# A change to a kernel

A Trainium2 kernel in raw Bass. Each change is traced through the code before it is run; then its result is given, and at the end why.

## The inputs

The reference program's inputs, by name, type and shape:

~~~text
x: float32 [64, 128, 256]
ctx_1024: float32 [64, 128, 256]
L0_xattn_W_q: float32 [256, 256]
L0_xattn_b_q: float32 [256]
L0_xattn_W_k: float32 [256, 256]
L0_xattn_b_k: float32 [256]
L0_xattn_W_v: float32 [256, 256]
L0_xattn_b_v: float32 [256]
L0_xattn_W_out: float32 [256, 256]
L0_xattn_b_out: float32 [256]
L0_ffn_W1: float32 [8, 256, 1024]
L0_ffn_b1: float32 [8, 1024]
L0_ffn_W2: float32 [8, 512, 256]
L0_ffn_b2: float32 [8, 256]
L0_ffn_Wr: float32 [256, 8]
L0_ffn_br: float32 [8]
~~~

## The kernel

This version passes the check below. Parts that the changes do not touch are left out, as marked.

~~~python
import math
from contextlib import ExitStack
import concourse.bass as bass
from concourse import mybir
F32 = mybir.dt.float32
F32R = mybir.dt.float32r
BF16 = mybir.dt.bfloat16
I32 = mybir.dt.int32
U32 = mybir.dt.uint32
ALU = mybir.AluOpType
ACT = mybir.ActivationFunctionType
AX_X = mybir.AxisListType.X
P = 128
D = 256
KC = D // P
H = 16
DH = D // H
# ... lines 18 to 20 left out
FC = F // P
EPS = 1e-5
SCALE = DH ** -0.5
GB = 4
LB = 8
HC = 4
NCH = H // HC
ROW = 272
TOK, GATE = D, D + 1
EB = 2 * P
# ... lines 31 to 36 left out
def sizes(NB):
    T = NB * P
# ... lines 39 to 41 left out
def moe_layer(nc, x, ctxT, wqT, wkT, wvT, woT, bo, w1, b1, w2, b2, br, cst, out):
    NB = x.shape[0]
    T, REG, NT = sizes(NB)
# ... lines 45 to 53 left out
    def real(t):
        return 0 <= t < NB
    def count(t, per=1, done=None):
        return t * per + (per if done is None else done)
    def groups(t, per=1):
        return (t // GB + 1) * per
# ... lines 60 to 77 left out
    with ExitStack() as ctx:
# ... lines 79 to 90 left out
        bank = [ctx.enter_context(nc.psum_tensor(f"bank{i}", [P, 512], F32)) for i in range(8)]
# ... lines 92 to 108 left out
        ident = consts[:, C_ID:C_ID + P]
# ... lines 110 to 148 left out
        xr = sb("rows", [P, LB, ROW], F32)
        nT = sb("xn2_T", [P, KC, P], F32)
# ... lines 151 to 174 left out
        s_vm = sem("v_proj_done"); s_v = sem("v_done")
        s_s = sem("scores_done"); s_mx = sem("max_done"); s_nmh = sem("max_hi_done"); s_nm = sem("minus_max_done")
        s_mt = sem("max_T_done"); s_mT = sem("max_T_copied"); s_mrow = [sem(f"max_rows_loaded{i}") for i in range(2)]
        s_st = sem("scoresT_done"); s_exp = sem("exp_done"); s_pv = sem("pv_done"); s_ct = sem("ctx_by_token_done")
        s_rs = sem("recip_done"); s_cn = sem("ctx_norm_done"); s_cT = sem("ctx_norm_T_done")
        s_ch = sem("ctx_hi_done"); s_cl = sem("ctx_lo_done"); s_out = sem("out_proj_done")
        s_xb = sem("xres_bo_done"); s_x2 = sem("x2_done"); s_x2d = [sem(f"x2_stored{i}") for i in range(2)]
        s_st2 = sem("ln2_stats_done"); s_mv2 = sem("ln2_mv_done"); s_ve2 = sem("ln2_ve_done")
        s_rs2 = sem("ln2_rstd_done"); s_n2 = sem("ln2_done")
        s_t3 = sem("xn2_T_done"); s_nT = sem("xn2_T_copied"); s_lg = sem("logits_done"); s_lgt = sem("logits_copied")
# ... lines 185 to 187 left out
        s_rk = sem("rank_done"); s_tp = sem("rank_read"); s_dsel = sem("dest_sel_done"); s_dstf = sem("dest_f_done")
# ... lines 189 to 227 left out
        def _(sp):
# ... lines 229 to 236 left out
            def before():
# ... lines 238 to 244 left out
                for dst, b in ((bob, bo), (brb, br)):
                    sp.dma_start(dst[:], b.rearrange("(o n) -> o n", o=1).to_broadcast([P, b.shape[0]])).then_inc(s_w, 16)
# ... lines 247 to 249 left out
            def slot(t):
                if real(t - 3):
                    sp.wait_ge(s_x2, count(t - 3))
# ... lines 253 to 314 left out
        def _(pe):
            mm = nc.tensor.matmul
            def split3(dst, a_hi, a_lo, b_hi, b_lo):
                n = len(a_hi)
                for c in range(n):
                    mm(dst, a_hi[c], b_hi[c], start=(c == 0), stop=False)
                    mm(dst, a_hi[c], b_lo[c], start=False, stop=False)
                    last = mm(dst, a_lo[c], b_hi[c], start=False, stop=(c == n - 1))
                return last
            def to_T(t, bk):
                pe.wait_ge(s_xn, count(t))
                for c in range(KC):
                    last = nc.tensor.transpose(bk[:, c * P:(c + 1) * P], xn[:, t % LB, c * P:(c + 1) * P], ident)
                last.then_inc(s_xT, 1)
            def qk_proj(g, o, bk):
                par = g % 2
                if o == 0:
                    pe.wait_ge(s_xl, GB * (g + 1))
                if o == 2:
                    pe.wait_ge(s_clo, KC * (g + 1))
                w, c0, src = (0 if o < 2 else 1), (o % 2) * P, (0 if o < 2 else KC)
                split3(bk[:, :],
                       [w_hi[w][:, c, c0:c0 + P] for c in range(KC)], [w_lo[w][:, c, c0:c0 + P] for c in range(KC)],
                       [t_hi[:, par, src + c, :] for c in range(KC)], [t_lo[:, par, src + c, :] for c in range(KC)]
                       ).then_inc(s_qk, 1)
            def v_proj(t, bk):
                q, par = t % GB, (t // GB) % 2
                pe.wait_ge(s_clo, KC * (t // GB + 1))
                sl = slice(q * P, (q + 1) * P)
                split3(bk[:, 0:D],
                       [t_hi[:, par, KC + c, sl] for c in range(KC)], [t_lo[:, par, KC + c, sl] for c in range(KC)],
                       [w_hi[2][:, c, :] for c in range(KC)], [w_lo[2][:, c, :] for c in range(KC)]
                       ).then_inc(s_vm, 1)
            def scores(t):
                g, par, sl = t // GB, (t // GB) % 2, slice((t % GB) * P, (t % GB + 1) * P)
                q_T = (qT0[:, g % 3, sl], qT1[:, g % 2, sl])
                if t % GB == 0:
                    pe.wait_ge(s_ev, GB * (t // GB + 1))
                if real(t - 2):
                    pe.wait_ge(s_exp, count(t - 2, NCH))
                for c in range(KC):
                    for b in range(NCH):
                        rows = slice(32 * b, 32 * (b + 1))
                        last = mm(bank[b][:, c * 2 * P:(c + 1) * 2 * P].rearrange("p (e n) -> p e n", e=2),
                                  q_T[c][rows, :], kT[rows, par, c, :, sl], start=True, stop=True)
                        if c == KC - 1:
                            last.then_inc(s_s, 1)
            def scores_T(t):
                g, par, sl = t // GB, (t // GB) % 2, slice((t % GB) * P, (t % GB + 1) * P)
                q_T = (qT0[:, g % 3, sl], qT1[:, g % 2, sl])
                pe.wait_ge(s_mrow[t % 2], pairs(t, 32))
                if real(t + 1):
                    pe.wait_ge(s_mx, count(t + 1, NCH))
                else:
                    pe.wait_ge(s_exp, count(t - 1, NCH))
                for b in range(NCH):
                    mm(bank[b][:, :], ones_bf[32 * b:32 * b + 2, :], nmr[32 * b:32 * b + 2, t % 2, :], start=True, stop=False)
                for r in range(HC):
                    c, e = r // 2, r % 2
                    for b in range(NCH):
                        rows = slice(32 * b, 32 * (b + 1))
                        last = mm(bank[b][:, r * P:(r + 1) * P], kT[rows, par, c, e, sl], q_T[c][rows, :],
                                  start=False, stop=(r == HC - 1))
                        if r == HC - 1:
                            last.then_inc(s_st, 1)
            def pv(t, b):
                pe.wait_ge(s_exp, count(t, NCH, b + 1))
                if b == 0:
                    pe.wait_ge(s_v, count(t))
                    if t == 0:
                        pe.wait_ge(s_bo, 1)
                    if real(t - 1):
                        pe.wait_ge(s_ct, count(t - 1))
                    if real(t - 3):
                        pe.wait_ge(s_lgt, count(t - 3))
                    if t % GB == 0 and real(t - 8):
                        pe.wait_ge(s_tp, groups(t - 8))
                    if t == EARLY + 4:
                        pe.wait_ge(s_cr, 1)
                for r in range(HC):
                    last = mm(bank[4][32 * r:32 * r + 32, b * P:(b + 1) * P], va[:, t % LB, HC * b + r, :],
                              pT[:, b, r * P:(r + 1) * P], start=True, stop=True)
                last.then_inc(s_pv, 1)
            def before():
                pe.wait_ge(s_const, 16)
                for q in range(GB):
                    to_T(q, bank[q])
                pe.wait_ge(s_wl, 2)
                for o in range(4):
                    qk_proj(0, o, bank[4 + o])
                for q in range(GB):
                    pe.wait_ge(s_xl, q + 1)
                    to_T(GB + q, bank[q])
                pe.wait_ge(s_wl, 4)
                for q in range(GB):
                    pe.wait_ge(s_ev, q + 1)
                    v_proj(q, bank[4 + q])
# ... lines 412 to 427 stand in the diff
                if real(t - 3):
                    pe.wait_ge(s_cl, count(t - 3))
                    pe.wait_ge(s_v, min(t + 4, NB))
                    split3(bank[7][:, 0:D], [ch[:, c, :] for c in range(KC)], [cl[:, c, :] for c in range(KC)],
                           [w_hi[3][:, c, :] for c in range(KC)], [w_lo[3][:, c, :] for c in range(KC)]
                           ).then_inc(s_out, 1)
            def ranks_and_logits(t):
                q = t % GB
                if q == 1 and real(t - 9):
                    pe.wait_ge(s_carry, groups(t - 9, GB + 1))
                    pe.wait_ge(s_ct, min(t - 1, NB))
                    if real(t - 4):
                        pe.wait_ge(s_nT, count(t - 4))
                    if t - 9 in (EARLY - GB, NB - GB):
                        mm(bank[4][:, CN:CN + E], ones_bf[:], cm[:, GB, :], start=True, stop=True).then_inc(s_cnt, 1)
                    mm(bank[4][:, RK:RK + GB * E], tri_bf[:], mask[:].rearrange("p b e -> p (b e)"), start=True, stop=False)
                    mm(bank[4][:, RK:RK + GB * E], ones_bf[:], cm[:, 0:GB, :].rearrange("p b e -> p (b e)"),
# ... lines 445 to 450 stand in the diff
            def keep_warm(n):
                for _ in range(n):
                    mm(bank[6][:, 0:D], w_hi[3][:, 0, 0:P], w_hi[3][:, 0, :], start=True, stop=True)
            def slot(t):
                q, g = t % GB, t // GB + 1
                if real(t):
                    scores(t)
                if t == 0:
                    to_T(LB, bank[6])
                    pe.wait_ge(s_bvr, 1)
                    for c in range(KC):
                        last = mm(bank[4][:, 0:D], ct[:, c].rearrange("p t m -> p (t m)"), w_in[:, 3, c, :],
                                  start=(c == 0), stop=(c == KC - 1))
                    last.then_inc(s_bvo, 1)
                    pe.wait_ge(s_set, 1)
                    pe.wait_ge(s_ones, 1)
                squares(t)
                if real(GB * g):
                    if real(t - 1):
                        pe.wait_ge(s_mT, count(t - 1))
                    qk_proj(g, q, bank[5])
                out_proj(t)
                ranks_and_logits(t)
                if 60 <= t <= NB:
                    keep_warm(8)
                if real(t - 1):
                    scores_T(t - 1)
                if real(t + 4):
                    if real(t - 3):
                        pe.wait_ge(s_x2, count(t - 3))
                    else:
                        pe.wait_ge(s_v, t + 4)
                    v_proj(t + 4, bank[7])
                if real(t):
                    pe.wait_ge(s_nm, count(t))
                    pe.wait_ge(s_ev, min(GB + t + 1, NB))
                    nc.tensor.transpose(bank[5][0:2 * H, 0:P // 2].bitcast(BF16),
                                        nm[:].rearrange("p t h -> p (t h)"), id_bf[:]).then_inc(s_mt, 1)
                if 60 <= t <= NB:
                    keep_warm(5)
                if real(t - 1):
                    pv(t - 1, 0)
                    pv(t - 1, 1)
                if real(t + 9):
                    pe.wait_ge(s_xl, t + 9)
                    to_T(t + 9, bank[6])
                if real(t - 1):
                    pv(t - 1, 2)
                    pv(t - 1, 3)
            def rows_T(i, u):
                pe.wait_ge(s_ld[u % 2], upto2(i, u))
                if has(i, u - 1):
                    pe.wait_ge(s_bl, upto(i, u - 1))
                for c in range(KC):
                    for t in range(ET):
                        last = nc.tensor.transpose(bank[5][:, c * EB + t * P:c * EB + (t + 1) * P],
                                                   xb[:, u % 2, t, c * P:(c + 1) * P], ident)
                last.then_inc(s_bT, 1)
            def up(i, u, bk, half, side):
                k = u % 2
                for m in range(HM):
                    at = side * F + (HM * half + m) * P
                    dst = bk[:, m * EB:(m + 1) * EB]
                    for c in range(KC):
                        mm(dst, w1h[k][:, c, at:at + P], xh[:, k, c, :], start=(c == 0), stop=False)
                        mm(dst, w1h[k][:, c, at:at + P], xl[:, k, c, :], start=False, stop=False)
                        last = mm(dst, w1l[k][:, c, at:at + P], xh[:, k, c, :], start=False, stop=(c == KC - 1))
                return last
            def down(i, u, e):
                pe.wait_ge(s_al, upto(i, u, 2))
                for t in range(ET):
                    if has(i, u - 1):
                        pe.wait_ge(s_yg, upto(i, u - 1, ET, t + 1))
                    dst = bank[6 + t][:, 0:D]
                    for c in range(FC):
                        h, l = (a[:, u % 2, c, t * P:(t + 1) * P] for a in (ah, al))
                        at = e * (FC * D) + c * D
                        mm(dst, h, w2h[:, bass.ds(at, D)], start=(c == 0), stop=False)
                        mm(dst, h, w2l[:, bass.ds(at, D)], start=False, stop=False)
                        last = mm(dst, l, w2h[:, bass.ds(at, D)], start=False, stop=(c == FC - 1))
                    last.then_inc(s_y, 1)
            def expert(i, u):
                return pe.value_load(tab[0:1, 0, bass.ds(blk(i, u), 1)], min_val=0, max_val=E - 1)
            def up_half(i, u, half):
                if half == 0:
                    pe.wait_ge(s_bl, upto(i, u))
                    pe.wait_ge(s_w1l, upto(i, u, KC))
                if has(i, u - 1):
                    pe.wait_ge(s_sa, upto(i, u - 1, FC, HM * (half + 1)))
                up(i, u, bank[2 * half], half, 0).then_inc(s_a, 1)
                if has(i, u - 1):
                    pe.wait_ge(s_ac, upto(i, u - 1, FC, HM * (half + 1)))
                up(i, u, bank[2 * half + 1], half, 1).then_inc(s_g, 1)
            def expert_slot(i, u, between=None):
                up_half(i, u, 0)
                if has(i, u + 1):
                    rows_T(i, u + 1)
                if between is not None:
                    ranks_and_logits(between)
                up_half(i, u, 1)
                if has(i, u - 1):
                    if isinstance(i, int) and blk(i, u) == 1:
                        pe.wait_ge(s_w2l, E // 2)
                        pe.wait_ge(s_w2lp, E)
                        pe.wait_ge(s_x2, NB)
                    down(i, u - 1, expert(i, u - 1))
            def last(i, u):
                down(i, u - 1, expert(i, u - 1))
            before()
            for t in range(NB + 1):
                slot(t)
                if t == 56:
                    pe.wait_ge(s_b1l, 16)
                    pe.wait_ge(s_xl, NB)
                    nc.tensor.transpose(bank[6][:, 0:E * 2 * FC], b1r[:], ident[0:E * 2 * FC, 0:E * 2 * FC]).then_inc(s_b1t, 1)
                if t == NB - 1:
                    pe.wait_ge(s_mT, NB)
                    rows_T(0, 0)
            for k in range(GB + 1):
                if k == 0:
                    keep_warm(8)
                squares(NB + 1 + k)
                out_proj(NB + 1 + k)
                expert_slot(k // U, k % U, NB + 1 + k)
            turns(pe, expert_slot, GB + 1)
            last(NTURN - 1, NT - U * (NTURN - 1))
        @block.scalar
        def _(act):
            def xT_hi(t, bk):
                q, par = t % GB, (t // GB) % 2
                act.wait_ge(s_xT, count(t))
                if q == 0 and real(t - LB):
                    act.wait_ge(s_qk, GB * (t // GB - 1))
                nc.scalar.activation(t_hi[:, par, 0:KC, q * P:(q + 1) * P],
                                     bk[:, 0:D].rearrange("p (c n) -> p c n", c=KC), ACT.Copy).then_inc(s_xh, 1)
            def ctx_hi(g, c):
                act.wait_ge(s_ldc[g % 2], (g // 2 + 1) * 16)
                act.wait_ge(s_vm, GB * (g - 1))
                nc.scalar.activation(t_hi[:, g % 2, KC + c, :], c_in[:, g % 2, c, :], ACT.Copy).then_inc(s_chi, 1)
            def qk_out(g, o, bk):
                par, c = g % 2, o % 2
                act.wait_ge(s_qk, GB * g + o + 1)
                if o == 0 and g >= 3:
                    act.wait_ge(s_st, GB * (g - 2) * NCH)
                if o > 0 and g >= 2:
                    act.wait_ge(s_st, GB * (g - 1) * NCH)
                if o < 2:
                    dst = qT0[:, g % 3, :] if o == 0 else qT1[:, g % 2, :]
                    nc.scalar.activation(dst, bk[:, :], ACT.Identity, bias=bqc[:, c:c + 1]).then_inc(s_ev, 1)
                else:
                    for e in range(2):
                        last = nc.scalar.activation(kT[:, par, c, e, :], bk[:, :], ACT.Identity,
                                                    bias=bke[:, c, e:e + 1], scale=consts[:, C_PAR + e:C_PAR + e + 1])
                    last.then_inc(s_ev, 1)
            def v_rows(t, bk):
                act.wait_ge(s_vm, count(t))
                if real(t - LB):
                    act.wait_ge(s_pv, count(t - LB, NCH))
                nc.scalar.activation(va[:, t % LB, :, 0:DH], bk[:, 0:D].rearrange("p (h d) -> p h d", h=H),
                                     ACT.Copy).then_inc(s_v, 1)
            def ln1_norm(t):
                k, h = (t // 2) % 2, t % 2
                act.wait_ge(s_rs1, pairs(t))
                if real(t - LB):
                    act.wait_ge(s_xT, count(t - LB))
                nc.scalar.activation(xn[:, t % LB, :], x_in[:, t % LB, :], ACT.Identity,
                                     bias=nb1[:, k, h:h + 1], scale=rs1[:, k, h:h + 1]).then_inc(s_xn, 1)
            def exps(t, b):
                act.wait_ge(s_st, count(t, NCH, b + 1))
                if real(t - 1):
                    act.wait_ge(s_pv, count(t - 1, NCH, b + 1))
                nc.scalar.activation(pT[:, b, :], bank[b][:, :], ACT.Exp, scale=SCALE).then_inc(s_exp, 1)
            def w_part_hi(n):
                act.wait_ge(s_wn[n], 16)
                nc.scalar.activation(w_hi[n], w_in[:, n], ACT.Copy).then_inc(s_wh, 1)
            def before():
                for n, w in enumerate((wqT, wkT, wvT, woT)):
                    act.dma_start(w_in[:, n], w.rearrange("(c p) n -> p c n", p=P)).then_inc(s_wn[n], 16)
                ln1_norm(0)
                ln1_norm(1)
                w_part_hi(0)
                ln1_norm(2)
                ln1_norm(3)
                w_part_hi(1)
                for q in range(GB):
                    xT_hi(q, bank[q])
                w_part_hi(2)
                ln1_norm(4)
                ln1_norm(5)
                w_part_hi(3)
                ln1_norm(6)
                ln1_norm(7)
                act.wait_ge(s_bke, 1)
                for o in range(4):
                    qk_out(0, o, bank[4 + o])
                for q in range(GB):
                    xT_hi(GB + q, bank[q])
                act.wait_ge(s_ones, 1)
                for q in range(GB):
                    v_rows(q, bank[4 + q])
                ln1_norm(LB)
                xT_hi(LB, bank[6])
                ln1_norm(LB + 1)
                act.wait_ge(s_chi, 2 * KC)
            def rows(t):
                act.wait_ge(s_rs2, count(t - 4))
                if real(t - 4 - LB):
                    act.wait_ge(s_free, count(t - 4 - LB))
                nc.scalar.activation(xr[:, (t - 4) % LB, 0:D], x2[:, t % 2, :], ACT.Identity,
# ... lines 660 to 672 stand in the diff
                    act.wait_ge(s_gd, groups(t - 8))
                    nc.scalar.activation(ge[:], gd[:], ACT.Exp).then_inc(s_ge, 1)
                if 60 <= t < 64:
                    w2_hi(2 * (t - 60))
                    w2_hi(2 * (t - 60) + 1)
                if t == NB - 1:
                    w1_hi(0, 0)
                if t == NB:
                    x_hi(0, 0)
                if real(t - 1):
                    for b in range(NCH):
                        exps(t - 1, b)
                if real(t):
                    act.wait_ge(s_mt, count(t))
                    if real(t - 2):
                        act.wait_ge(s_mrow[t % 2], pairs(t - 2, 32))
                    nc.scalar.activation(nmT[:, t % 2, :], bank[5][0:2 * H, 0:P // 2].bitcast(BF16),
                                         ACT.Copy).then_inc(s_mT, 1)
                if real(t - 2):
                    act.wait_ge(s_cT, count(t - 2))
                    if real(t - 3):
                        act.wait_ge(s_out, count(t - 3))
                    nc.scalar.activation(ch[:], cT[:], ACT.Copy).then_inc(s_ch, 1)
                if real(t + 4):
                    v_rows(t + 4, bank[7])
                if real(t + 9):
# ... lines 699 to 704 stand in the diff
                act.wait_ge(s_w2[e], 16)
                if e == 0:
                    act.wait_ge(s_vm, NB)
                sl = slice(e * FC * D, (e + 1) * FC * D)
                nc.scalar.activation(w2h[:, sl], w2l[:, sl].bitcast(F32), ACT.Copy).then_inc(s_w2h, 1)
            def w1_hi(i, u):
                if has(i, u - 2):
                    act.wait_ge(s_g, upto(i, u - 2, 2))
                for c in range(KC):
                    act.wait_ge(s_w1[u % 2][c], upto2(i, u))
                    nc.scalar.activation(w1h[u % 2][:, c, :], w1r[u % 2][:, c, :], ACT.Copy).then_inc(s_w1h, 1)
            def x_hi(i, u):
                act.wait_ge(s_bT, upto(i, u))
                if has(i, u - 2):
                    act.wait_ge(s_g, upto(i, u - 2, 2))
                nc.scalar.activation(xh[:, u % 2].rearrange("p c n -> p (c n)"), bank[5][:, :], ACT.Copy).then_inc(s_bh, 1)
            def silu(i, u, half):
                act.wait_ge(s_a, upto(i, u, 2, half + 1))
                act.wait_ge(s_meta, upto(i, u))
                for m in range(HM):
                    c = HM * half + m
                    if has(i, u - 1):
                        act.wait_ge(s_ac, upto(i, u - 1, FC, c + 1))
                    nc.scalar.activation(sa[:, c, :], bank[2 * half][:, m * EB:(m + 1) * EB], ACT.Silu,
                                         bias=b1c[:, u % 2, c:c + 1]).then_inc(s_sa, 1)
            def gated_bias(i, u):
                if isinstance(i, int) and blk(i, u) == 0:
                    act.wait_ge(s_b2, 16)
                act.wait_ge(s_meta, upto(i, u))
                e = act.value_load(tab[0:1, 0, bass.ds(blk(i, u), 1)], min_val=0, max_val=E - 1)
                if has(i, u - 2):
                    act.wait_ge(s_yg, upto(i, u - 2, ET))
                for t in range(ET):
                    nc.scalar.activation(b2g[:, u % 2, t, :], b2r[:, bass.ds(e * D, D)], ACT.Copy,
                                         scale=gt[:, u % U, t:t + 1]).then_inc(s_bg, 1)
            def act_hi(i, u, half):
                act.wait_ge(s_ac, upto(i, u, FC, HM * (half + 1)))
                if has(i, u - 2):
                    act.wait_ge(s_y, upto(i, u - 2, ET))
                sl = slice(HM * half, HM * (half + 1))
                nc.scalar.activation(ah[:, u % 2, sl, :], ac[:, sl, :], ACT.Copy).then_inc(s_ah, 1)
            def first_slot():
                silu(0, 0, 0)
                w1_hi(0, 1)
                silu(0, 0, 1)
                x_hi(0, 1)
                rows(NB + 2)
                act_hi(0, 0, 0)
                gated_bias(0, 0)
                act_hi(0, 0, 1)
            def expert_slot(i, u):
                if has(i, u + 1):
                    w1_hi(i, u + 1)
                silu(i, u, 0)
                act_hi(i, u, 0)
                gated_bias(i, u)
                silu(i, u, 1)
                if has(i, u + 1):
                    x_hi(i, u + 1)
                act_hi(i, u, 1)
            def prepare(t):
                if 56 <= t < 60:
                    if t == 56:
                        act.wait_ge(s_xT, NB)
                        act.wait_ge(s_clo, KC * (NB // GB))
                    for e in range(2 * (t - 56), 2 * (t - 55)):
                        act.dma_start(w2l[:, e * FC * D:(e + 1) * FC * D].bitcast(F32).rearrange("p (c n) -> p c n", c=FC),
                                      w2[e].rearrange("(c p) n -> p c n", p=P)).then_inc(s_w2[e], 16)
            def idle_rows(experts):
                for e in experts:
                    r = act.value_load(prow[0:1, e:e + 1], min_val=0, max_val=E * REG - EB)
                    act.dma_start(xs[bass.ds(r, EB), :].rearrange("(t p) c -> p t c", p=P), pad).then_inc(s_pd, 16)
            before()
            for t in range(NB + 1):
                slot(t)
                prepare(t)
            slot(NB + 1)
            first_slot()
            for k in range(1, GB + 1):
                slot(NB + 1 + k)
# ... lines 785 to 793 left out
        def _(dve):
# ... lines 795 to 816 left out
            def top2(t):
                n, b0 = groups(t), t % LB
                dve.wait_ge(s_lgt, count(t + GB - 1))
# ... lines 820 to 825 left out
            def onehots(t):
                n = groups(t)
# ... lines 828 to 830 left out
                for k in range(TOPK):
                    last = V.tensor_tensor(oh[:, :, k, :], ixf[:, :, k:k + 1].to_broadcast([P, GB, E]),
                                           consts[:, C_I8:C_I8 + E].rearrange("p (o e) -> p o e", o=1).to_broadcast([P, GB, E]),
                                           ALU.is_equal)
                last.then_inc(s_oh, 1)
                dve.wait_ge(s_oh, n)
                V.tensor_tensor(mask[:], oh[:, :, 0, :], oh[:, :, 1, :], ALU.add).then_inc(s_mask, 1)
            def carry(t, q):
                if q == 0:
                    dve.wait_ge(s_mask, groups(t))
                    V.tensor_copy(cm[:, 0, :], cm[:, GB, :]).then_inc(s_carry, 1)
                dve.wait_ge(s_carry, groups(t, GB + 1) - (GB - q))
                V.tensor_tensor(cm[:, q + 1, :], cm[:, q, :], mask[:, q, :], ALU.add).then_inc(s_carry, 1)
            def gates(t, step):
                n = groups(t)
# ... lines 846 to 859 left out
            def ranks(t):
                dve.wait_ge(s_rk, groups(t))
                V.tensor_tensor(tpos[:], bank[4][:, RK:RK + GB * E].rearrange("p (b e) -> p b e", b=GB),
                                consts[:, C_BASE:C_BASE + E].rearrange("p (o e) -> p o e", o=1).to_broadcast([P, GB, E]),
                                ALU.add).then_inc(s_tp, 1)
            def dests(t):
                n = groups(t)
                dve.wait_ge(s_tp, n)
                for k in range(TOPK):
                    V.tensor_tensor(dsel[:, :, k, :], oh[:, :, k, :], tpos[:], ALU.mult).then_inc(s_dsel, 1)
            def dest_sums(t):
                n = groups(t)
                dve.wait_ge(s_dsel, TOPK * n)
                V.tensor_reduce(dstf[:], dsel[:], AX_X, ALU.add).then_inc(s_dstf, 1)
            def row_ends(t):
                n = groups(t)
# ... lines 876 to 881 left out
                V.tensor_tensor(xr[:, b0:b0 + GB, GATE:GATE + E], gg[:, :, 0, :], gg[:, :, 1, :], ALU.add)
                V.tensor_copy(xr[:, b0:b0 + GB, TOK].bitcast(I32), tokf[:, b0:b0 + GB]).then_inc(s_route, 1)
# ... lines 884 to 887 left out
            def before():
# ... lines 889 to 892 left out
                V.memset(xr[:, :, GATE + E:ROW], 0.0)
# ... lines 894 to 896 left out
                for c in range(KC):
                    last = V.tensor_tensor(bke[:, c, :], bkc[:, c:c + 1].to_broadcast([P, 2]),
                                           consts[:, C_PAR:C_PAR + 2], ALU.mult)
                last.then_inc(s_bke, 1)
# ... lines 901 to 910 left out
                V.tensor_copy(id_bf[:], ident)
                for b in range(LB):
                    last = V.tensor_scalar(tokf[:, b:b + 1], consts[:, C_P:C_P + 1], float(P * b), None, ALU.add)
                last.then_inc(s_set, 1)
                for c in range(KC):
                    last = V.tensor_copy(ct[:, c].rearrange("p t m -> p (t m)"), bvc[:, c:c + 1].to_broadcast([P, P]))
                last.then_inc(s_bvr, 1)
# ... lines 918 to 920 left out
            def logits_out(t):
                dve.wait_ge(s_lg, count(t))
                V.tensor_tensor(lg[:, t % LB, :], bank[4][:, LG:LG + E], brb[:], ALU.add).then_inc(s_lgt, 1)
# ... lines 924 to 934 left out
            def last_sums(t):
                u = t - 3
                if real(t - 2):
                    dve.wait_ge(s_pv, count(t - 2, NCH))
                    V.transpose(ct[:].rearrange("p b t m -> p (b t m)"), bank[4][:, :]).then_inc(s_ct, 1)
                    dve.wait_ge(s_ct, count(t - 2))
# ... lines 941 to 943 left out
                if real(u):
                    dve.wait_ge(s_out, count(u))
                    dve.wait_ge(s_xb, count(u))
                    dve.wait_ge(s_n2, count(u - 2))
                    dve.wait_ge(s_x2d[u % 2], pairs(u - 2, 16))
                    V.tensor_tensor(x2[:, u % 2, :], bank[7][:, 0:D], xrb[:, u % 2, :], ALU.add).then_inc(s_x2, 1)
                if real(t - 2):
                    dve.wait_ge(s_rs, count(t - 2))
                    for k in range(2):
                        last = V.tensor_tensor(cn[:, :, :, k, :].rearrange("p c t m -> p c t m"), ct[:, k:NCH:2, :, 0:DH],
                                               rs[:, k:NCH:2, :].rearrange("p c (t o) -> p c t o", o=1)
                                               .to_broadcast([P, KC, P // DT, DH]), ALU.mult)
                    last.then_inc(s_cn, 1)
                if real(u):
                    dve.wait_ge(s_x2, count(u))
# ... lines 959 to 986 left out
            def slot(t):
                q = t % GB
                if real(t - 2):
                    dve.wait_ge(s_pv, count(t - 2, NCH))
                    V.transpose(ct[:].rearrange("p b t m -> p (b t m)"), bank[4][:, :]).then_inc(s_ct, 1)
# ... lines 992 to 998 left out
                if real(t - 2):
                    dve.wait_ge(s_ct, count(t - 2))
# ... lines 1001 to 1012 left out
                if real(u):
                    dve.wait_ge(s_out, count(u))
                    dve.wait_ge(s_xb, count(u))
                    if real(u - 2):
                        dve.wait_ge(s_n2, count(u - 2))
                        dve.wait_ge(s_x2d[u % 2], pairs(u - 2, 16))
                    V.tensor_tensor(x2[:, u % 2, :], bank[7][:, 0:D], xrb[:, u % 2, :], ALU.add).then_inc(s_x2, 1)
                if real(t - 2):
                    dve.wait_ge(s_rs, count(t - 2))
                    for k in range(2):
                        last = V.tensor_tensor(cn[:, :, :, k, :].rearrange("p c t m -> p c t m"), ct[:, k:NCH:2, :, 0:DH],
                                               rs[:, k:NCH:2, :].rearrange("p c (t o) -> p c t o", o=1)
                                               .to_broadcast([P, KC, P // DT, DH]), ALU.mult)
                    last.then_inc(s_cn, 1)
                if real(u):
                    dve.wait_ge(s_x2, count(u))
# ... lines 1029 to 1121 left out
            def sums_upto(dst, src):
                scr = scratch[:, 0:E * E].rearrange("p (e k) -> p e k", e=E)
                step(V.tensor_tensor(scr, consts[:, C_T8:C_T8 + E * E].rearrange("p (e k) -> p e k", e=E),
                                     src.rearrange("p (o k) -> p o k", o=1).to_broadcast([P, E, E]), ALU.mult))
                step(V.tensor_reduce(dst, scr, AX_X, ALU.add))
# ... lines 1127 to 1175 left out
            def idle_tile():
                V.memset(pad, 0.0).then_inc(s_padz, 1)
                dve.wait_ge(s_padz, 1)
                for t in range(ET):
                    last = V.tensor_scalar(pad[:, t, TOK:TOK + 1].bitcast(I32), consts[:, C_P:C_P + 1], float(T + t * P), None, ALU.add)
                last.then_inc(s_pad, 1)
# ... lines 1182 to 1243 left out
        def _(pool):
# ... lines 1245 to 1263 left out
            def scatter(t):
                for k in range(TOPK):
                    G.indirect_dma_start(out=xs[:, :],
                                         out_offset=bass.IndirectOffsetOnAxis(
                                             ap=dsti[:, (t // GB) % 2, t % GB, k:k + 1], axis=0),
                                         in_=xr[:, t % LB, :], in_offset=None).then_inc(s_sc, 16)
# ... lines 1270 to 1289 left out
            def slot(t):
                q, g = t % GB, t // GB + 1
                if real(t - 2):
                    u = t - 2
                    pool.wait_ge(s_ldr[u % 2], pairs(u, 16))
                    if real(u - 2):
                        pool.wait_ge(s_x2, count(u - 2))
# ... lines 1297 to 1301 left out
                if real(t - 10):
                    pool.wait_ge(s_route, groups(t - 10))
                    scatter(t - 10)
                if real(t - 3):
                    u, k = t - 3, (t - 3) % 2
                    if real(u - 2):
                        pool.wait_ge(s_n2, count(u - 2))
# ... lines 1309 to 1355 left out
def shape_constants(NB):
    import numpy as np
    T, REG, NBLK = sizes(NB)
# ... lines 1359 to 1379 left out
    NB = inputs["x"].shape[0]
# ... lines 1381 to 1399 left out
~~~

## The check

Each version is built for the chip and then run in the instruction-level simulator with its race detector on. The run must end, and the outputs must be finite and agree with the reference within bounds. A version can fail by a data race, a semaphore race, a deadlock, NaN or inf, wrong values, a read of memory that it has not written, or a refusal by the build. The simulator fills memory that was never written with NaN and refuses most reads of bytes that still belong to an earlier tile. The race detector takes semaphore waits and drains, with what follows from them, as order. Queue order serves between TensorE's matmuls and transposes, except in the row-tile case below; on another engine it does not order a compute instruction's write after an earlier compute instruction's read, whatever the distance. It also counts as data races, when nothing orders them, two engines on one PSUM bank and 32-partition quadrant, reads included; two matmuls from different row tiles of one tiling mode into one bank and quadrant; and two Pool instructions in which different Q7 cores both read or both write the same 16 partitions, the cores being counted from each operand's start partition. A wait on an engine's compute instruction covers its earlier compute instructions. Most reads of SBUF or PSUM bytes last written under another tensor's name are refused, padding included.

## Change 1, to the kernel above

~~~diff
--- before.py
+++ after.py
@@ -412,16 +412,12 @@
                 pe.wait_ge(s_v, GB)
                 pe.wait_ge(s_xl, LB)
             def squares(t):
-                q = t % GB
                 if real(t - 4):
                     pe.wait_ge(s_n2, count(t - 4))
-                    pe.wait_ge(s_ct, min(t - 1, NB))
-                    if not real(t - 2):
-                        pe.wait_ge(s_lgt, count(t - 5))
-                        if q == 2 and real(t - 10):
-                            pe.wait_ge(s_tp, groups(t - 10))
+                    if real(t - 5):
+                        pe.wait_ge(s_nT, count(t - 5))
                     for c in range(KC):
-                        last = nc.tensor.transpose(bank[4][:, c * P:(c + 1) * P],
+                        last = nc.tensor.transpose(bank[7][:, D + c * P:D + (c + 1) * P],
                                                    xr[:, (t - 4) % LB, c * P:(c + 1) * P], ident)
                     last.then_inc(s_t3, 1)
             def out_proj(t):
@@ -445,6 +441,11 @@
                        start=False, stop=True).then_inc(s_rk, 1)
                 if real(t - 4):
                     pe.wait_ge(s_nT, count(t - 4))
+                    pe.wait_ge(s_ct, min(t - 1, NB))
+                    if not real(t - 2):
+                        pe.wait_ge(s_lgt, count(t - 5))
+                        if q == 2 and real(t - 10):
+                            pe.wait_ge(s_tp, groups(t - 10))
                     for c in range(KC):
                         last = mm(bank[4][:, LG:LG + E], nT[:, c, :], wrs[:, c, :], start=(c == 0), stop=(c == KC - 1))
                     last.then_inc(s_lg, 1)
@@ -660,13 +661,13 @@
                                      bias=nb2[:, t % 2:t % 2 + 1], scale=rs2[:, t % 2:t % 2 + 1]).then_inc(s_n2, 1)
             def slot(t):
                 q, g = t % GB, t // GB + 1
-                if real(t - 4) and t != NB + 2:
+                if real(t - 4) and t > NB and t != NB + 2:
                     rows(t)
                 if real(t - 4):
                     act.wait_ge(s_t3, count(t - 4))
                     if real(t - 5):
                         act.wait_ge(s_lg, count(t - 5))
-                    nc.scalar.activation(nT[:].rearrange("p c n -> p (c n)"), bank[4][:, 0:D], ACT.Copy).then_inc(s_nT, 1)
+                    nc.scalar.activation(nT[:].rearrange("p c n -> p (c n)"), bank[7][:, D:2 * D], ACT.Copy).then_inc(s_nT, 1)
                 if real(GB * g):
                     qk_out(g, q, bank[5])
                 if q == 0 and real(t - 8):
@@ -699,6 +700,8 @@
                     xT_hi(t + 9, bank[6])
                 if q % 2 == 0 and real(GB * (g + 1)):
                     ctx_hi(g + 1, q // 2)
+                if t < NB and real(t - 3):
+                    rows(t + 1)
                 if real(t + 10):
                     ln1_norm(t + 10)
             def w2_hi(e):
~~~

### Trace

1. Hunks in order.
- `squares`: drops the waits on `s_ct`, `s_lgt` and `s_tp`, adds `s_nT >= count(t - 5)`, and moves the two transposes from bank 4 columns 0..255 to bank 7 columns 256..511.
- `ranks_and_logits`: the removed waits now stand before the logits matmuls in bank 4.
- ACT `slot`, top: `rows(t)` runs here only for t > NB, t != NB+2. The `nT` copy reads bank 7 columns 256..511.
- ACT `slot`, end: `rows(t + 1)` for 3 <= t < NB.

2. Coverage of `rows`. Slot 3 runs `rows(4)` for tile 0, a middle slot 20 runs `rows(21)` for tile 17, and slot NB-1 runs `rows(NB)` for tile NB-4. `rows(NB+1)` comes in slot NB+1, `rows(NB+2)` in `first_slot`, and `rows(NB+3)` in slot NB+3. Tiles 0..NB-1 each appear once, in order. The indices follow the argument: `rows(21)` uses x2, nb2 and rs2 at 21 % 2 = 1, and tile 17 has the same parity. Closed.

3. Can the earlier `rows(t + 1)` deadlock? It waits `s_rs2 >= t-2`, the statistics of tile t-3. DVE forms x2 of t-3 after `s_out >= count(t-3)`, which PE's `out_proj(t)` raises. That needs `s_cl` of t-3, whose ACT input `ch` is copied in slot t-1. No printed edge returns to ACT after `rows(t + 1)` in slot t. The xr guard is `s_free >= count(t-11)`; scatter of t-11 is in pool slot t-1. Parts of the DVE and pool code are left out, so this closes only on the printed lines.

4. Is bank 7 free when `squares(t)` starts? Its last PE writer was `v_proj(t+3)` in slot t-1, evacuated by `v_rows(t + 3, bank[7])`. In ACT slot t-1 that precedes `rows(t)`, so `s_n2 >= count(t-4)` covers it. DVE's read of `bank[7][:, 0:D]` for x2 of t-4 precedes the statistics that `rows(t)` waits for. At t=4, `s_n2 >= 1` covers `v_rows(7)` and x2 of tile 0. The old readers are closed by `pe.wait_ge(s_n2, count(t - 4))`. The previous `nT` read is closed by `s_nT >= count(t-5)`.

5. Is bank 4 still ordered for the logits? `s_ct >= min(t-1, NB)` covers DVE's transpose of tile t-2. In the tail, `s_lgt` and `s_tp` retain their places before the matmul. `nT` is single-buffered, and ACT waits `s_lg >= count(t-5)` before overwriting it. The logits wait `s_nT >= count(t-4)`. In the steady range, `pv(t - 1, 0)` waits `s_lgt` for t-4. Closed for what is printed.

6. What touches bank 7 after `squares(t)`? PE next runs `qk_proj` into bank 5, then `out_proj(t)`, which writes `bank[7][:, 0:D]`. ACT, after `act.wait_ge(s_t3, count(t - 4))`, reads `bank[7][:, D:2 * D]`. The columns are disjoint, but bank and all four quadrants are the same. The Trainium skill's PSUM page says a TensorE write and a ScalarE read in one bank and quadrant collide even at disjoint columns. Does something order the copy before `out_proj`?

7. Take t=4. `squares(4)` raises `s_t3` to 1, and the ACT copy for tile 0 may begin. `out_proj(4)` waits:
- `s_cl >= count(1)` = 2. Tile 1's `ch` is copied in ACT slot 3, under `real(t - 2)`, before the slot 4 copy of `nT`. The line raising `s_cl` is left out; its input is ready without that copy.
- `s_v >= min(8, NB)` = 8: raised by `v_rows(7)` in ACT slot 3, again earlier than the copy.
The intervening `qk_proj` waits `s_mT >= 4`, raised in ACT slot 3, and for q = 0 `s_xl`. None covers `s_nT` = 1. The first wait on that value is `pe.wait_ge(s_nT, count(t - 4))` in `ranks_and_logits(4)`, after `out_proj(4)` was issued.

8. Does the ordering exist in reverse? ACT's copy waits `s_t3` and `s_lg >= count(t-5)`; neither follows `out_proj(t)` of the same slot. `s_t3` is attached to the transpose before it. So the pair is unordered both ways. At t=20 the waits are `s_cl >= 18` and `s_v >= 24`, both due from slot 19, against the copy raising `s_nT` to 17: same gap. At t=NB+1 `s_v` stays NB and `out_proj` still has no `s_nT` wait.

9. Before the change the transposes lay in bank 4, so this pair was in different banks; the move created the conflict. `v_proj(t + 4, bank[7])` comes after `ranks_and_logits(t)`, so the `s_nT` wait there covers it. DVE's x2 read of t-3 waits `s_out`, but ACT's copy may also still run then: two readers of bank 7, VectorE and ScalarE, with no printed order between them. The same missing order permits that second conflict.

10. Ranking: the PE write of `out_proj(t)` against ACT's `nT` read in bank 7 is first met at t=4; the DVE/ACT read pair follows from it. Operands are legal, and no printed cycle of waits appears. The one reservation is the left-out producer of `s_cl`. The forecast is a PSUM bank conflict reported as a data race.

Verdict before the run: it fails with a data race (chance of passing: 8 in 100).

### Result

The version failed with a data race.

~~~text
PsumBankConflict: PSUM bank conflict (core 0): Activation READ(bank7) and the earlier PE WRITE(bank7) both use PSUM bank 7, partitions 0-31, and nothing orders them: the earlier instruction is PE instruction #296 and engine Activation is only synchronized with PE instructions through #284.
Prior Instruction I-2109 :  PE Matmult out=[dt.float32@bank7_set:[[512, 128], [1, 256]]] in=[dt.float32r@w_out_hi_set+256:[[512, 128], [1, 256]], dt.float32r@ctxT_lo_set+128:[[256, 128], [1, 128]]] start_tensor_calc=False stop_tensor_calc=True tile_size=(128, 128) tile_position=(0, 0)  update:S[out_proj_done]++1
Current Instruction I-11014 : ACT Activation wait:S[xn2_T_done]>=1 out=[dt.float32@xn2_T_set:[[256, 128], [1, 256]]] in=[dt.float32@bank7_set+256:[[512, 128], [1, 256]], 0, 1, 0] func=ActivationFunctionType.Copy  update:S[xn2_T_copied]++1
~~~

## Trying a fix

Steps 6 to 8 found it: PE #296 (I-2109) is `out_proj(4)`'s last matmul; I-11014's `s_t3` wait reaches only #284. `out_proj` needs `s_nT`. In the tail that wait might deadlock, and `squares(NB + 3)` likely meets DVE reads of `down`'s bank 7: keep bank 4 there.

~~~diff
--- before.py
+++ after.py
@@ -417,10 +417,19 @@
                     if real(t - 5):
                         pe.wait_ge(s_nT, count(t - 5))
+                    if t > NB:
+                        pe.wait_ge(s_ct, min(t - 1, NB))
+                        if not real(t - 2):
+                            pe.wait_ge(s_lgt, count(t - 5))
+                            if t % GB == 2 and real(t - 10):
+                                pe.wait_ge(s_tp, groups(t - 10))
+                    bk, c0 = (bank[7], D) if t <= NB else (bank[4], 0)
                     for c in range(KC):
-                        last = nc.tensor.transpose(bank[7][:, D + c * P:D + (c + 1) * P],
+                        last = nc.tensor.transpose(bk[:, c0 + c * P:c0 + (c + 1) * P],
                                                    xr[:, (t - 4) % LB, c * P:(c + 1) * P], ident)
                     last.then_inc(s_t3, 1)
             def out_proj(t):
                 if real(t - 3):
+                    if real(t - 4) and t <= NB:
+                        pe.wait_ge(s_nT, count(t - 4))
                     pe.wait_ge(s_cl, count(t - 3))
                     pe.wait_ge(s_v, min(t + 4, NB))
@@ -668,5 +677,6 @@
                     if real(t - 5):
                         act.wait_ge(s_lg, count(t - 5))
-                    nc.scalar.activation(nT[:].rearrange("p c n -> p (c n)"), bank[7][:, D:2 * D], ACT.Copy).then_inc(s_nT, 1)
+                    src = bank[7][:, D:2 * D] if t <= NB else bank[4][:, 0:D]
+                    nc.scalar.activation(nT[:].rearrange("p c n -> p (c n)"), src, ACT.Copy).then_inc(s_nT, 1)
                 if real(GB * g):
                     qk_out(g, q, bank[5])
~~~

Up to slot NB, `out_proj(t)` follows the `nT` copy, and DVE's x2 read follows `s_out`, so both pairs in bank 7 are ordered. The copy needs only `squares(t)` and older logits, so no cycle appears. For t > NB the transposes use bank 4 behind the original waits. The remaining risk is the earlier `rows(t + 1)` against left-out DVE and pool lines; a pass is likely. Chance of passing: 85 in 100.

The patched version passed the check.

The pass confirms that the added `s_nT` wait closes the reported pair (simulator only; not run on a chip). It cures the fault. It gives up the overlap of `out_proj` with the `nT` copy up to t=NB and, for t > NB, the move to bank 7. The deadlock and the meeting with `down` in the tail were guessed from left-out lines. The added wait runs only up to t=NB, so in slots NB+1 and NB+2 it is the bank 4 hunks that keep the copy and `out_proj` in different banks. No run tried the wait there instead, so the need to return to bank 4 is unproven.

## Why change 1 failed

The deciding rule, in the stated check and the Trainium skill's PSUM page, is that two engines may not use one bank and quadrant at once, even at disjoint columns. Before the change the copy read bank 4, so this pair used different banks. The page measured a hardware error on trn2, usually with wrong data for the reader, so on a chip the error, and mostly wrong data in `nT`, are to be expected whenever the two overlap in time.

The trace in hindsight. Steps 6 to 8 decided it. Step 4 is false as a general statement: once tile t+3 is not real, `v_proj(t + 3)` is not the last PE writer of bank 7. Up to t=NB+2 that writer is `out_proj(t - 1)`, which the step's sentence on x2 covers. Before `squares(NB + 3)` it is likely `down`, run by the second `expert_slot` into `bank[6 + t]`, and the step does not check its reader (not run); the patched version uses bank 4 there. The patched version repeats the `s_ct`, `s_lgt` and `s_tp` waits in `squares` for t > NB, because its tail transposes write bank 4 again. Steps 3 and 7 also rest on left-out lines, for the absence of a deadlock and for `s_cl`; the message confirms that no order reached the pair. Step 9's second pair, the ACT and DVE reads of bank 7, is likely in the failing version (the message reports only the first pair). The patched version lacks it, because `out_proj` waits `s_nT` before it raises `s_out`, and later tiles use bank 4.

To carry over. When a result moves into free columns of a PSUM bank, check for its write and for its evacuating read that every access by a different engine to that bank and quadrant is ordered before or after it, whatever the columns.
